# A change to a kernel

A Trainium2 kernel in Tile. Each change is traced through the code before it is run; then its result is given, and at the end why.

## The inputs

From the reference program:

~~~python
kernel_name = 'mk_adj_resnorm_d2_adj_512_871908'
def setup_inputs(seed: int = 0):
    np.random.seed(seed)
    _w = jnp.asarray
    def _rec_inputs():
        import jax
        import jax.numpy as jnp
        _gk = jax.random.key(seed)
        x = -0.001547 + 1.001 * jax.random.normal(jax.random.fold_in(_gk, 1), (128, 128, 512), jnp.float32)
        _a = jax.random.bernoulli(jax.random.fold_in(_gk, 2), 0.0625, (128, 128))
        _a = jnp.logical_or(_a, jnp.swapaxes(_a, -1, -2))
        _a = jnp.logical_or(_a, jnp.eye(128, dtype=bool))
        _af = _a.astype(jnp.float32)
        _af = _af * jax.random.uniform(jax.random.fold_in(_gk, 3), (128, 128), jnp.float32, 0.05, 0.237401)
        adj = _af
        return x, adj
    x, adj = _rec_inputs()
    def _L0_gnn_setup():
        import jax, jax.numpy as jnp
        import numpy as np
        key = jax.random.key(seed)
        k1, k2, k3, k4 = jax.random.split(key, 4)
        B, D, N = (4, 128, 512)
        scale = 1.0 / np.sqrt(2 * D)
        x = jax.random.normal(k1, (B, D, N), dtype=jnp.float32)
        W1 = jax.random.normal(k2, (D, D), dtype=jnp.float32) * scale
        W2 = jax.random.normal(k3, (D, D), dtype=jnp.float32) * scale
        b = jax.random.normal(k4, (D,), dtype=jnp.float32) * scale
        return {'x': x, 'W1': W1, 'W2': W2, 'b': b}
    _L0_gnn_all = _L0_gnn_setup()
    _L0_gnn_in = {k: v for k, v in _L0_gnn_all.items() if k in ('b', )}
    del _L0_gnn_all
    def _L1_gnn_setup():
        import jax, jax.numpy as jnp
        import numpy as np
        B, N, D, H = (16, 1025, 512, 8)
        LN_EPS = 1e-05
        def _make_mask(key, n):
            n_proto = n - 1
            adj = jax.random.bernoulli(key, 0.03, (n_proto, n_proto)).astype(jnp.float32)
            adj = jnp.clip(adj + adj.T + jnp.eye(n_proto, dtype=jnp.float32), 0.0, 1.0)
            mask = jnp.zeros((n, n), dtype=jnp.float32)
            mask = mask.at[0, :].set(1.0).at[:, 0].set(1.0)
            mask = mask.at[1:, 1:].set(adj)
            return mask
        key = jax.random.key(seed)
        ks = jax.random.split(key, 7)
        s = 1.0 / np.sqrt(D)
        return {'x': jax.random.normal(ks[0], (B, N, D), dtype=jnp.float32), 'w_qkv': jax.random.uniform(ks[1], (D, 3 * D), dtype=jnp.float32, minval=-s, maxval=s), 'w_proj': jax.random.uniform(ks[2], (D, D), dtype=jnp.float32, minval=-s, maxval=s), 'b_proj': jnp.zeros((D,), dtype=jnp.float32), 'ln_gamma': jnp.ones((D,), dtype=jnp.float32), 'ln_beta': jnp.zeros((D,), dtype=jnp.float32), 'attn_mask': _make_mask(ks[3], N)}
    _L1_gnn_all = _L1_gnn_setup()
    _L1_gnn_in = {k: v for k, v in _L1_gnn_all.items() if k in ('w_qkv', 'w_proj', 'b_proj', 'ln_gamma', 'ln_beta', )}
    del _L1_gnn_all
    return {
        "x": x,
        "adj": adj,
        "L0_gnn_b": _L0_gnn_in["b"],
        "L1_gnn_w_qkv": _L1_gnn_in["w_qkv"],
        "L1_gnn_w_proj": _L1_gnn_in["w_proj"],
        "L1_gnn_b_proj": _L1_gnn_in["b_proj"],
        "L1_gnn_ln_gamma": _L1_gnn_in["ln_gamma"],
        "L1_gnn_ln_beta": _L1_gnn_in["ln_beta"],
    }
~~~

## The kernel

This version passes the check below.

~~~python
from contextlib import ExitStack
import concourse.bass as bass
import concourse.tile as tile
from concourse import mybir
from concourse.masks import make_identity
from concourse._compat import with_exitstack
FP = mybir.dt.float32
AF = mybir.ActivationFunctionType
ALU = mybir.AluOpType
AX = mybir.AxisListType
H = 8
EPS = 1e-5
MASKED = -1e30
@with_exitstack
def tile_adj_resnorm_d2(
    ctx: ExitStack,
    tc: tile.TileContext,
    x: bass.AP,
    adj: bass.AP,
    b0: bass.AP,
    w_qkv: bass.AP,
    w_proj: bass.AP,
    b_proj: bass.AP,
    ln_gamma: bass.AP,
    ln_beta: bass.AP,
    out: bass.AP,
):
    nc = tc.nc
    B, T, D = x.shape
    P = 128
    assert T == P and D == 512 and B % 4 == 0
    G = 4
    NG = B // G
    KC = D // P
    HD = D // H
    HP = H // 2
    scale = HD ** -0.5
    const = ctx.enter_context(tc.tile_pool(name="const", bufs=1))
    xpool = ctx.enter_context(tc.tile_pool(name="xpool", bufs=7))
    group = ctx.enter_context(tc.tile_pool(name="group", bufs=2))
    work = ctx.enter_context(tc.tile_pool(name="work", bufs=2))
    small = ctx.enter_context(tc.tile_pool(name="small", bufs=4))
    ps_1 = ctx.enter_context(tc.tile_pool(name="ps_1", bufs=4, space=bass.MemoryType.PSUM))
    ps_2 = ctx.enter_context(tc.tile_pool(name="ps_2", bufs=2, space=bass.MemoryType.PSUM))
    xs, rs, qkTs, vs, xTs, es, mv0s = {}, {}, {}, {}, {}, {}, {}
    def load_x(g):
        xt = xpool.tile([P, G, D], FP, tag="xt", name=f"xt_{g}")
        nc.sync.dma_start(xt, x[g * G : (g + 1) * G].rearrange("b t d -> t b d"))
        xs[g] = xt
    adj_sb = const.tile([P, P], FP, name="adj_sb")
    nc.scalar.dma_start(adj_sb, adj)
    b0_sb = const.tile([P, 1], FP, name="b0_sb")
    nc.scalar.dma_start(b0_sb, b0.rearrange("(p o) -> p o", o=1))
    load_x(0)
    wqkv_sb = const.tile([P, KC, 3 * D], FP, name="wqkv_sb")
    for j in range(3):
        nc.scalar.dma_start(
            wqkv_sb[:, :, j * D : (j + 1) * D],
            w_qkv[:, j * D : (j + 1) * D].rearrange("(c p) f -> p c f", p=P),
        )
    wproj_sb = const.tile([P, KC, D], FP, name="wproj_sb")
    nc.scalar.dma_start(wproj_sb, w_proj.rearrange("(c p) f -> p c f", p=P))
    def rows(vec, name):
        t = const.tile([P, D], FP, name=name)
        nc.scalar.dma_start(t, bass.AP(tensor=vec.tensor, offset=vec.offset, ap=[[0, P], [1, D]]))
        return t
    bproj_sb = rows(b_proj, "bproj_sb")
    gamma_sb = rows(ln_gamma, "gamma_sb")
    beta_sb = rows(ln_beta, "beta_sb")
    ident = const.tile([P, P], FP, name="ident")
    make_identity(nc, ident)
    mhalf = const.tile([P, G], FP, name="mhalf")
    nc.vector.memset(mhalf, -0.5)
    adjT_ps = ps_1.tile([P, P], FP, tag="ps1", name="adjT_ps")
    nc.tensor.transpose(adjT_ps, adj_sb, ident)
    adjT = const.tile([P, P], FP, name="adjT")
    nc.vector.tensor_copy(adjT, adjT_ps)
    mask = const.tile([P, P], FP, name="mask")
    nc.vector.tensor_scalar(mask, adj_sb, 0.0, MASKED, op0=ALU.is_equal, op1=ALU.mult)
    mask_b = mask[:, None, :].to_broadcast([P, H, P])
    def rstd_of(mv, n, name):
        ve = small.tile([P, n], FP, tag=f"ve{n}", name=f"ve_{name}")
        nc.vector.tensor_scalar(ve, mv[:, :, 1], EPS, None, op0=ALU.add)
        r = small.tile([P, n], FP, tag=f"rstd{n}", name=f"rstd_{name}")
        nc.gpsimd.tensor_tensor(r, ve, mhalf[:, :n], op=ALU.pow)
        return r
    def stats(mv, src, name):
        st = small.tile([P, 6], FP, tag="bnst", name=f"st_{name}")
        nc.vector.bn_stats(st, src)
        nc.vector.bn_aggr(mv, st)
    def conv(b):
        g, i = divmod(b, G)
        xt = xs[g]
        if i == 0:
            rs[g] = small.tile([P, G], FP, tag="r", name=f"r_{g}")
        pa = ps_1.tile([P, D], FP, tag="ps1", name=f"pa_{b}")
        nc.tensor.matmul(pa, adjT, xt[:, i, :], start=True, stop=True)
        nc.vector.tensor_reduce(rs[g][:, i : i + 1], pa, AX.X, ALU.max)
        if i < G - 1:
            return
        r = rs.pop(g)
        nc.vector.tensor_scalar(r, r, b0_sb, 0.0, op0=ALU.add, op1=ALU.max)
        mv = small.tile([P, G, 2], FP, tag="mv0", name=f"mv0_{g}")
        for j in range(G):
            nc.vector.tensor_scalar(xt[:, j, :], xt[:, j, :], r[:, j : j + 1], None, op0=ALU.add)
            stats(mv[:, j, :], xt[:, j, :], f"0_{g}_{j}")
        mv0s[g] = mv, rstd_of(mv, G, f"0_{g}")
    def transpose_x(b):
        g, i = divmod(b, G)
        xt = xs[g]
        mv, rstd = mv0s[g]
        if i == 0:
            xTs[g] = group.tile([P, KC, G, P], FP, tag="xT", name=f"xT_{g}")
        nc.vector.tensor_scalar(
            xt[:, i, :], xt[:, i, :], mv[:, i, 0:1], rstd[:, i : i + 1],
            op0=ALU.subtract, op1=ALU.mult,
        )
        pt = ps_1.tile([P, KC, P], FP, tag="ps1", name=f"ptx_{b}")
        for c in range(KC):
            nc.tensor.transpose(pt[:, c, :], xt[:, i, c * P : (c + 1) * P], ident)
        nc.scalar.copy(xTs[g][:, :, i, :], pt)
    def qk(g, c):
        xT = xTs[g]
        if c == 0:
            qkTs[g] = group.tile([P, 2 * KC, G, P], FP, tag="qkT", name=f"qkT_{g}")
        pq = ps_1.tile([P, G, P], FP, tag="ps1", name=f"pq_{g}_{c}")
        for kc in range(KC):
            nc.tensor.matmul(
                pq, wqkv_sb[:, kc, c * P : (c + 1) * P], xT[:, kc],
                start=(kc == 0), stop=(kc == KC - 1),
            )
        if c < KC:
            nc.scalar.activation(qkTs[g][:, c], pq, AF.Copy, scale=scale)
        else:
            nc.vector.tensor_copy(qkTs[g][:, c], pq)
    def vproj(g, i):
        xT = xTs[g]
        if i == 0:
            vs[g] = group.tile([P, G, D], FP, tag="v", name=f"v_{g}")
        pv = ps_1.tile([P, D], FP, tag="ps1", name=f"pv_{g}_{i}")
        for kc in range(KC):
            nc.tensor.matmul(
                pv, xT[:, kc, i, :], wqkv_sb[:, kc, 2 * D :],
                start=(kc == 0), stop=(kc == KC - 1),
            )
        nc.scalar.copy(vs[g][:, i, :], pv)
    def scores(b):
        g, i = divmod(b, G)
        qkT = qkTs[g]
        psc = ps_2.tile([P, 2, HP, P], FP, tag="ps2", name=f"psc_{b}")
        for hp in range(HP):
            for s in range(2):
                hs = slice(s * HD, (s + 1) * HD)
                nc.tensor.matmul(
                    psc[:, s, hp, :], qkT[hs, hp, i, :], qkT[hs, KC + hp, i, :],
                    start=True, stop=True,
                )
        e = work.tile([P, H, P], FP, tag="e", name=f"e_{b}")
        nc.vector.tensor_tensor(e, psc.rearrange("p s a m -> p (s a) m"), mask_b, op=ALU.add)
        nmax = small.tile([P, H], FP, tag="nmax", name=f"nmax_{b}")
        nc.vector.tensor_reduce(nmax, e, AX.X, ALU.max, negate=True)
        sums = small.tile([P, H], FP, tag="sums", name=f"sums_{b}")
        for j in range(H):
            nc.scalar.activation(
                e[:, j, :], e[:, j, :], AF.Exp, bias=nmax[:, j : j + 1],
                accum_out=sums[:, j : j + 1],
            )
        rsum = small.tile([P, H], FP, tag="rsum", name=f"rsum_{b}")
        nc.vector.reciprocal(rsum, sums)
        nc.vector.tensor_tensor(e, e, rsum[:, :, None].to_broadcast([P, H, P]), op=ALU.mult)
        es[b] = e
    def transpose_e(b):
        e = es.pop(b)
        ppt = ps_2.tile([P, H, P], FP, tag="ps2", name=f"ppt_{b}")
        for j in range(H):
            nc.tensor.transpose(ppt[:, j, :], e[:, j, :], ident)
        eT = work.tile([P, H, P], FP, tag="eT", name=f"eT_{b}")
        nc.scalar.copy(eT, ppt)
        return eT
    def attend(b, eT):
        g, i = divmod(b, G)
        pav = ps_1.tile([P, HP, P], FP, tag="ps1", name=f"pav_{b}")
        for hp in range(HP):
            for s in range(2):
                h = 2 * hp + s
                nc.tensor.matmul(
                    pav[s * HD : (s + 1) * HD, hp, :], vs[g][:, i, h * HD : (h + 1) * HD],
                    eT[:, s * HP + hp, :], start=True, stop=True,
                )
        oT = work.tile([P, HP, P], FP, tag="oT", name=f"oT_{b}")
        nc.scalar.copy(oT, pav)
        return oT
    def project(b, oT):
        g, i = divmod(b, G)
        po = ps_1.tile([P, D], FP, tag="ps1", name=f"po_{b}")
        for c in range(KC):
            nc.tensor.matmul(
                po, oT[:, c, :], wproj_sb[:, c, :], start=(c == 0), stop=(c == KC - 1),
            )
        o = work.tile([P, D], FP, tag="o", name=f"o_{b}")
        nc.vector.tensor_tensor(o, po, bproj_sb, op=ALU.add)
        res = work.tile([P, D], FP, tag="res", name=f"res_{b}")
        nc.gpsimd.tensor_tensor(res, xs[g][:, i, :], o, op=ALU.add)
        mv = small.tile([P, 1, 2], FP, tag="mv1", name=f"mv1_{b}")
        stats(mv[:, 0, :], o, f"1_{b}")
        rstd = rstd_of(mv, 1, f"1_{b}")
        nc.vector.scalar_tensor_tensor(
            o, o, mv[:, 0, 0:1], gamma_sb, op0=ALU.subtract, op1=ALU.mult,
        )
        nc.vector.scalar_tensor_tensor(o, o, rstd, beta_sb, op0=ALU.mult, op1=ALU.add)
        y = work.tile([P, D], FP, tag="y", name=f"y_{b}", bufs=4)
        nc.vector.tensor_tensor(y, res, o, op=ALU.add)
        mv2 = small.tile([P, 1, 2], FP, tag="mv2", name=f"mv2_{b}")
        stats(mv2[:, 0, :], y, f"2_{b}")
        rstd2 = rstd_of(mv2, 1, f"2_{b}")
        nc.vector.tensor_scalar(
            y, y, mv2[:, 0, 0:1], rstd2, op0=ALU.subtract, op1=ALU.mult,
        )
        nc.sync.dma_start(out[b], y)
    A_DENSE, A_TRANS, A_CONV = 5, 9, 14
    with tc.manual_schedule(engines={mybir.EngineType.PE}):
        for s in range(-A_CONV, B):
            here, nxt = 0 <= s, 0 <= s + 1 < B
            u, t, w = s + A_DENSE, s + A_TRANS, s + A_CONV
            dense = 0 <= u < B
            if w % G == 0 and w // G + 1 < NG:
                load_x(w // G + 1)
            if here:
                eT = transpose_e(s)
            if nxt:
                scores(s + 1)
            if dense:
                qk(u // G, u % G)
            if here:
                oT = attend(s, eT)
            if dense:
                qk(u // G, KC + u % G)
            if here:
                project(s, oT)
            if dense:
                vproj(u // G, u % G)
            if 0 <= t < B:
                transpose_x(t)
            if w < B:
                conv(w)
_INS = [
    "x", "adj", "L0_gnn_b", "L1_gnn_w_qkv", "L1_gnn_w_proj", "L1_gnn_b_proj",
    "L1_gnn_ln_gamma", "L1_gnn_ln_beta",
]
def kernel(**inputs):
    import numpy as _np
    import concourse.bacc as _bacc
    import concourse.tile as _tile
    from concourse.bass_utils import run_bass_kernel_spmd as _run
    nc = _bacc.Bacc("TRN2", target_bir_lowering=False, num_devices=1)
    arrays, args = {}, []
    for name in _INS:
        a = _np.ascontiguousarray(inputs[name])
        arrays[f"in_{name}_dram"] = a
        args.append(nc.dram_tensor(f"in_{name}_dram", a.shape, mybir.dt.from_np(a.dtype), kind="ExternalInput").ap())
    args.append(nc.dram_tensor("out_dram", inputs["x"].shape, FP, kind="ExternalOutput").ap())
    with _tile.TileContext(nc) as tc:
        tile_adj_resnorm_d2(tc, *args)
    r = _run(nc, [arrays], core_ids=[0])
    return r.results[0]["out_dram"]
~~~

## The check

Each version is built for the chip and then run in the instruction-level simulator with its race detector on. The run must end, and the outputs must be finite and agree with the reference within bounds. A version can fail by a data race, a semaphore race, a deadlock, NaN or inf, wrong values, a read of memory that it has not written, or a refusal by the build. The simulator fills memory that was never written with NaN and refuses most reads of bytes that still belong to an earlier tile. Tile gives a tile its slot at its first write; tiles of one tag take their slots in the order in which the code first writes them, while other ready work may be reordered; a deadlock over slots is found when the kernel is built.

## Change 1, to the kernel above

~~~diff
--- before.py
+++ after.py
@@ -5,12 +5,16 @@
 from concourse.masks import make_identity
 from concourse._compat import with_exitstack
 FP = mybir.dt.float32
+FR = mybir.dt.float32r
+I32 = mybir.dt.int32
 AF = mybir.ActivationFunctionType
 ALU = mybir.AluOpType
 AX = mybir.AxisListType
 H = 8
 EPS = 1e-5
 MASKED = -1e30
+HIGH = -4096
+HALF = 4096.0
 @with_exitstack
 def tile_adj_resnorm_d2(
     ctx: ExitStack,
@@ -37,40 +41,25 @@
     scale = HD ** -0.5
     const = ctx.enter_context(tc.tile_pool(name="const", bufs=1))
     xpool = ctx.enter_context(tc.tile_pool(name="xpool", bufs=7))
-    group = ctx.enter_context(tc.tile_pool(name="group", bufs=2))
+    group = ctx.enter_context(tc.tile_pool(name="group", bufs=1))
     work = ctx.enter_context(tc.tile_pool(name="work", bufs=2))
     small = ctx.enter_context(tc.tile_pool(name="small", bufs=4))
+    dram = ctx.enter_context(tc.tile_pool(name="dram", bufs=16, space=bass.MemoryType.DRAM))
     ps_1 = ctx.enter_context(tc.tile_pool(name="ps_1", bufs=4, space=bass.MemoryType.PSUM))
     ps_2 = ctx.enter_context(tc.tile_pool(name="ps_2", bufs=2, space=bass.MemoryType.PSUM))
-    xs, rs, qkTs, vs, xTs, es, mv0s = {}, {}, {}, {}, {}, {}, {}
-    def load_x(g):
-        xt = xpool.tile([P, G, D], FP, tag="xt", name=f"xt_{g}")
-        nc.sync.dma_start(xt, x[g * G : (g + 1) * G].rearrange("b t d -> t b d"))
-        xs[g] = xt
+    xs, x1s, rms, pa, mv0s, pts, hs, forms = {}, {}, {}, {}, {}, {}, {}, {}
+    pps, qkTs, vs, pscs, es, ppts, eTs = {}, {}, {}, {}, {}, {}, {}
+    pavs, oTs, xbs, pos, os, mv1s, norms = {}, {}, {}, {}, {}, {}, {}
+    def load_x(b):
+        xt = xpool.tile([P, D], FP, tag="xt", name=f"xt_{b}")
+        nc.sync.dma_start(xt, x[b])
+        xs[b] = xt
     adj_sb = const.tile([P, P], FP, name="adj_sb")
     nc.scalar.dma_start(adj_sb, adj)
     b0_sb = const.tile([P, 1], FP, name="b0_sb")
     nc.scalar.dma_start(b0_sb, b0.rearrange("(p o) -> p o", o=1))
-    load_x(0)
-    wqkv_sb = const.tile([P, KC, 3 * D], FP, name="wqkv_sb")
-    for j in range(3):
-        nc.scalar.dma_start(
-            wqkv_sb[:, :, j * D : (j + 1) * D],
-            w_qkv[:, j * D : (j + 1) * D].rearrange("(c p) f -> p c f", p=P),
-        )
-    wproj_sb = const.tile([P, KC, D], FP, name="wproj_sb")
-    nc.scalar.dma_start(wproj_sb, w_proj.rearrange("(c p) f -> p c f", p=P))
-    def rows(vec, name):
-        t = const.tile([P, D], FP, name=name)
-        nc.scalar.dma_start(t, bass.AP(tensor=vec.tensor, offset=vec.offset, ap=[[0, P], [1, D]]))
-        return t
-    bproj_sb = rows(b_proj, "bproj_sb")
-    gamma_sb = rows(ln_gamma, "gamma_sb")
-    beta_sb = rows(ln_beta, "beta_sb")
     ident = const.tile([P, P], FP, name="ident")
     make_identity(nc, ident)
-    mhalf = const.tile([P, G], FP, name="mhalf")
-    nc.vector.memset(mhalf, -0.5)
     adjT_ps = ps_1.tile([P, P], FP, tag="ps1", name="adjT_ps")
     nc.tensor.transpose(adjT_ps, adj_sb, ident)
     adjT = const.tile([P, P], FP, name="adjT")
@@ -78,76 +67,150 @@
     mask = const.tile([P, P], FP, name="mask")
     nc.vector.tensor_scalar(mask, adj_sb, 0.0, MASKED, op0=ALU.is_equal, op1=ALU.mult)
     mask_b = mask[:, None, :].to_broadcast([P, H, P])
-    def rstd_of(mv, n, name):
+    w_h = const.tile([P, KC, 3 * D], FR, name="w_h")
+    w_l = const.tile([P, KC, 3 * D], FR, name="w_l")
+    w_d = const.tile([P, KC, 3 * D], FR, name="w_d")
+    raws = {}
+    def load_w(c):
+        raws[c] = work.tile([P, KC, P], FP, tag="o", bufs=5, name=f"wraw_{c}")
+        nc.sync.dma_start(raws[c], w_qkv[:, c * P : (c + 1) * P].rearrange("(c p) f -> p c f", p=P))
+    def split_w(c):
+        cs = slice(c * P, (c + 1) * P)
+        raw = raws.pop(c)
+        if c < KC:
+            nc.vector.tensor_scalar(raw, raw, scale, None, op0=ALU.mult)
+        wh = work.tile([P, KC, P], FP, tag="xh", name=f"wh_{c}")
+        nc.vector.tensor_scalar(wh.bitcast(I32), raw.bitcast(I32), HIGH, None, op0=ALU.bitwise_and)
+        nc.scalar.copy(w_h[:, :, cs], wh)
+        nc.vector.tensor_tensor(raw, raw, wh, op=ALU.subtract)
+        nc.scalar.activation(w_l[:, :, cs], raw, AF.Copy, scale=HALF)
+        nc.vector.scalar_tensor_tensor(
+            w_d[:, :, cs], wh, -1.0 / HALF, raw, op0=ALU.mult, op1=ALU.add,
+        )
+    wproj_sb = const.tile([P, KC, D], FP, name="wproj_sb")
+    nc.scalar.dma_start(wproj_sb, w_proj.rearrange("(c p) f -> p c f", p=P))
+    def row(vec):
+        return bass.AP(tensor=vec.tensor, offset=vec.offset, ap=[[0, P], [1, D]])
+    bproj_sb = const.tile([P, D], FP, name="bproj_sb")
+    nc.scalar.dma_start(bproj_sb, row(b_proj))
+    gamma_sb = const.tile([P, D], FP, name="gamma_sb")
+    nc.scalar.dma_start(gamma_sb, row(ln_gamma))
+    mhalf = const.tile([P, G], FP, name="mhalf")
+    nc.vector.memset(mhalf, -0.5)
+    def norm_of(mv, n, name):
         ve = small.tile([P, n], FP, tag=f"ve{n}", name=f"ve_{name}")
-        nc.vector.tensor_scalar(ve, mv[:, :, 1], EPS, None, op0=ALU.add)
+        nc.gpsimd.tensor_scalar(ve, mv[:, :, 1], EPS, None, op0=ALU.add)
         r = small.tile([P, n], FP, tag=f"rstd{n}", name=f"rstd_{name}")
         nc.gpsimd.tensor_tensor(r, ve, mhalf[:, :n], op=ALU.pow)
         return r
+    def shift_of(mv, r, n, name):
+        nm = small.tile([P, n], FP, tag=f"nm{n}", name=f"nm_{name}")
+        nc.gpsimd.tensor_scalar(nm, mv[:, :, 0], -1.0, None, op0=ALU.mult)
+        nc.gpsimd.tensor_tensor(nm, nm, r, op=ALU.mult)
+        return nm
     def stats(mv, src, name):
         st = small.tile([P, 6], FP, tag="bnst", name=f"st_{name}")
         nc.vector.bn_stats(st, src)
         nc.vector.bn_aggr(mv, st)
     def conv(b):
         g, i = divmod(b, G)
-        xt = xs[g]
         if i == 0:
-            rs[g] = small.tile([P, G], FP, tag="r", name=f"r_{g}")
-        pa = ps_1.tile([P, D], FP, tag="ps1", name=f"pa_{b}")
-        nc.tensor.matmul(pa, adjT, xt[:, i, :], start=True, stop=True)
-        nc.vector.tensor_reduce(rs[g][:, i : i + 1], pa, AX.X, ALU.max)
-        if i < G - 1:
+            rms[g] = small.tile([P, G], FP, tag="rm", name=f"rm_{g}")
+        pa[b] = ps_1.tile([P, D], FP, tag="ps1", name=f"pa_{b}")
+        nc.tensor.matmul(pa[b], adjT, xs[b], start=True, stop=True)
+    def conv_max(b):
+        g, i = divmod(b, G)
+        nc.vector.tensor_reduce(rms[g][:, i : i + 1], pa.pop(b), AX.X, ALU.max)
+    def relu_0(b, n):
+        g, i = divmod(b, G)
+        r = rms[g][:, i : i + n]
+        nc.gpsimd.tensor_scalar(r, r, b0_sb, 0.0, op0=ALU.add, op1=ALU.max)
+        if i == 0:
+            mv0s[g] = small.tile([P, G, 2], FP, tag="mv0", name=f"mv0_{g}")
+    def add_0(b):
+        g, i = divmod(b, G)
+        nc.scalar.activation(xs[b], xs[b], AF.Identity, bias=rms[g][:, i : i + 1])
+    def stats_0(b):
+        g, i = divmod(b, G)
+        stats(mv0s[g][:, i, :], xs[b], f"0_{b}")
+    def rstd_0(b, n):
+        g, i = divmod(b, G)
+        mv = mv0s[g][:, i : i + n, :]
+        rstd = norm_of(mv, n, f"0_{b}")
+        nm = shift_of(mv, rstd, n, f"0_{b}")
+        for k in range(n):
+            norms[b + k, 0] = rstd[:, k : k + 1], nm[:, k : k + 1]
+    def norm_0(b):
+        rstd, nm = norms.pop((b, 0))
+        nc.scalar.activation(xs[b], xs[b], AF.Identity, bias=nm, scale=rstd)
+    def keep_0(b):
+        x1s[b] = dram.tile([P, D], FP, tag="x1", name=f"x1_{b}")
+        nc.sync.dma_start(x1s[b], xs[b])
+    def transpose_x(b):
+        g, i = divmod(b, G)
+        pts[b] = ps_1.tile([P, KC, P], FP, tag="ps1", name=f"ptx_{b}")
+        xt = xs[b]
+        for c in range(KC):
+            nc.tensor.transpose(pts[b][:, c, :], xt[:, c * P : (c + 1) * P], ident)
+    def split_x(b):
+        g, i = divmod(b, G)
+        if i == 0:
+            forms[g] = [
+                group.tile([P, KC, G, P], FR, tag=f"x{n}", name=f"x{n}_{g}") for n in "hld"
+            ]
+        fh, fl, fd = (f[:, :, i, :] for f in forms[g])
+        pt = pts.pop(b)
+        xh = work.tile([P, KC, P], FP, tag="xh", name=f"xh_{b}")
+        nc.vector.tensor_scalar(xh.bitcast(I32), pt.bitcast(I32), HIGH, None, op0=ALU.bitwise_and)
+        hs[b] = fh, xh
+        nc.vector.tensor_tensor(fl, pt, xh, op=ALU.subtract)
+        nc.vector.scalar_tensor_tensor(
+            fd, fl.bitcast(FP), -HALF, xh, op0=ALU.mult, op1=ALU.add,
+        )
+    def split_high(b):
+        nc.scalar.copy(*hs.pop(b))
+    def product(key, two, terms):
+        if two:
+            pp = ps_2.tile([P, 2, D], FP, tag="ps2", name=f"pp_{key}")
+            pm, pd = pp[:, 0, :], pp[:, 1, :]
+        else:
+            pm = ps_1.tile([P, D], FP, tag="ps1", name=f"pm_{key}")
+            pd = ps_1.tile([P, D], FP, tag="ps1", name=f"pd_{key}")
+        for kc in range(KC):
+            h, l, _ = terms(kc)
+            nc.tensor.matmul(pm, *h, start=(kc == 0), stop=False)
+            nc.tensor.matmul(pm, *l, start=False, stop=(kc == KC - 1))
+        for kc in range(KC):
+            nc.tensor.matmul(pd, *terms(kc)[2], start=(kc == 0), stop=(kc == KC - 1))
+        pps[key] = pm, pd
+    def dense(g, j):
+        parts = [*zip(forms[g], (w_h, w_l, w_d))]
+        if j < G:
+            product((g, j), j % 2 == 0, lambda kc: [(f[:, kc, j, :], w[:, kc, 2 * D :]) for f, w in parts])
             return
-        r = rs.pop(g)
-        nc.vector.tensor_scalar(r, r, b0_sb, 0.0, op0=ALU.add, op1=ALU.max)
-        mv = small.tile([P, G, 2], FP, tag="mv0", name=f"mv0_{g}")
-        for j in range(G):
-            nc.vector.tensor_scalar(xt[:, j, :], xt[:, j, :], r[:, j : j + 1], None, op0=ALU.add)
-            stats(mv[:, j, :], xt[:, j, :], f"0_{g}_{j}")
-        mv0s[g] = mv, rstd_of(mv, G, f"0_{g}")
-    def transpose_x(b):
-        g, i = divmod(b, G)
-        xt = xs[g]
-        mv, rstd = mv0s[g]
-        if i == 0:
-            xTs[g] = group.tile([P, KC, G, P], FP, tag="xT", name=f"xT_{g}")
-        nc.vector.tensor_scalar(
-            xt[:, i, :], xt[:, i, :], mv[:, i, 0:1], rstd[:, i : i + 1],
-            op0=ALU.subtract, op1=ALU.mult,
-        )
-        pt = ps_1.tile([P, KC, P], FP, tag="ps1", name=f"ptx_{b}")
-        for c in range(KC):
-            nc.tensor.transpose(pt[:, c, :], xt[:, i, c * P : (c + 1) * P], ident)
-        nc.scalar.copy(xTs[g][:, :, i, :], pt)
-    def qk(g, c):
-        xT = xTs[g]
-        if c == 0:
+        c, k = divmod(j - G, 2)
+        cs = slice(k * D + c * P, k * D + (c + 1) * P)
+        product(
+            (g, j), j % 2 == 0,
+            lambda kc: [(w[:, kc, cs], f[:, kc].rearrange("p g t -> p (g t)")) for f, w in parts],
+        )
+    def dense_to(g, j):
+        if j == 0:
+            vs[g] = group.tile([P, G, D], FP, tag="v", bufs=2, name=f"v_{g}")
             qkTs[g] = group.tile([P, 2 * KC, G, P], FP, tag="qkT", name=f"qkT_{g}")
-        pq = ps_1.tile([P, G, P], FP, tag="ps1", name=f"pq_{g}_{c}")
-        for kc in range(KC):
-            nc.tensor.matmul(
-                pq, wqkv_sb[:, kc, c * P : (c + 1) * P], xT[:, kc],
-                start=(kc == 0), stop=(kc == KC - 1),
-            )
-        if c < KC:
-            nc.scalar.activation(qkTs[g][:, c], pq, AF.Copy, scale=scale)
-        else:
-            nc.vector.tensor_copy(qkTs[g][:, c], pq)
-    def vproj(g, i):
-        xT = xTs[g]
-        if i == 0:
-            vs[g] = group.tile([P, G, D], FP, tag="v", name=f"v_{g}")
-        pv = ps_1.tile([P, D], FP, tag="ps1", name=f"pv_{g}_{i}")
-        for kc in range(KC):
-            nc.tensor.matmul(
-                pv, xT[:, kc, i, :], wqkv_sb[:, kc, 2 * D :],
-                start=(kc == 0), stop=(kc == KC - 1),
-            )
-        nc.scalar.copy(vs[g][:, i, :], pv)
+        if j < G:
+            return vs[g][:, j, :]
+        c, k = divmod(j - G, 2)
+        return qkTs[g][:, k * KC + c].rearrange("p g t -> p (g t)")
+    def dense_main(g, j):
+        nc.scalar.activation(dense_to(g, j), pps[g, j][0], AF.Copy, scale=1.0 + 1.0 / HALF)
+    def dense_rest(g, j):
+        dst = dense_to(g, j) if j else vs[g][:, 0, :]
+        nc.vector.tensor_tensor(dst, dst, pps.pop((g, j))[1], op=ALU.add)
     def scores(b):
         g, i = divmod(b, G)
         qkT = qkTs[g]
-        psc = ps_2.tile([P, 2, HP, P], FP, tag="ps2", name=f"psc_{b}")
+        pscs[b] = psc = ps_2.tile([P, 2, HP, P], FP, tag="ps2", name=f"psc_{b}")
         for hp in range(HP):
             for s in range(2):
                 hs = slice(s * HD, (s + 1) * HD)
@@ -155,94 +218,179 @@
                     psc[:, s, hp, :], qkT[hs, hp, i, :], qkT[hs, KC + hp, i, :],
                     start=True, stop=True,
                 )
-        e = work.tile([P, H, P], FP, tag="e", name=f"e_{b}")
-        nc.vector.tensor_tensor(e, psc.rearrange("p s a m -> p (s a) m"), mask_b, op=ALU.add)
+    def masked(b):
+        e = work.tile([P, H, P], FP, tag="e", bufs=4, name=f"e_{b}")
+        nc.vector.tensor_tensor(
+            e, pscs.pop(b).rearrange("p s a m -> p (s a) m"), mask_b, op=ALU.add,
+        )
+        es[b] = e
+    def row_max(b):
         nmax = small.tile([P, H], FP, tag="nmax", name=f"nmax_{b}")
-        nc.vector.tensor_reduce(nmax, e, AX.X, ALU.max, negate=True)
+        nc.vector.tensor_reduce(nmax, es[b], AX.X, ALU.max, negate=True)
+        es[b] = es[b], nmax
+    def exps(b):
+        e, nmax = es[b]
         sums = small.tile([P, H], FP, tag="sums", name=f"sums_{b}")
         for j in range(H):
             nc.scalar.activation(
                 e[:, j, :], e[:, j, :], AF.Exp, bias=nmax[:, j : j + 1],
                 accum_out=sums[:, j : j + 1],
             )
-        rsum = small.tile([P, H], FP, tag="rsum", name=f"rsum_{b}")
-        nc.vector.reciprocal(rsum, sums)
-        nc.vector.tensor_tensor(e, e, rsum[:, :, None].to_broadcast([P, H, P]), op=ALU.mult)
-        es[b] = e
+        es[b] = e, sums
+    def weights(b):
+        e, sums = es[b]
+        nc.vector.reciprocal(sums, sums)
+        nc.vector.tensor_tensor(e, e, sums[:, :, None].to_broadcast([P, H, P]), op=ALU.mult)
     def transpose_e(b):
-        e = es.pop(b)
-        ppt = ps_2.tile([P, H, P], FP, tag="ps2", name=f"ppt_{b}")
+        e, _ = es.pop(b)
+        ppts[b] = ps_2.tile([P, H, P], FP, tag="ps2", name=f"ppt_{b}")
         for j in range(H):
-            nc.tensor.transpose(ppt[:, j, :], e[:, j, :], ident)
-        eT = work.tile([P, H, P], FP, tag="eT", name=f"eT_{b}")
-        nc.scalar.copy(eT, ppt)
-        return eT
-    def attend(b, eT):
-        g, i = divmod(b, G)
-        pav = ps_1.tile([P, HP, P], FP, tag="ps1", name=f"pav_{b}")
+            nc.tensor.transpose(ppts[b][:, j, :], e[:, j, :], ident)
+    def weights_T(b):
+        eTs[b] = work.tile([P, H, P], FP, tag="eT", bufs=1, name=f"eT_{b}")
+        nc.scalar.copy(eTs[b], ppts.pop(b))
+    def attend(b):
+        g, i = divmod(b, G)
+        eT = eTs.pop(b)
+        pavs[b] = ps_1.tile([P, HP, P], FP, tag="ps1", name=f"pav_{b}")
         for hp in range(HP):
             for s in range(2):
                 h = 2 * hp + s
                 nc.tensor.matmul(
-                    pav[s * HD : (s + 1) * HD, hp, :], vs[g][:, i, h * HD : (h + 1) * HD],
+                    pavs[b][s * HD : (s + 1) * HD, hp, :], vs[g][:, i, h * HD : (h + 1) * HD],
                     eT[:, s * HP + hp, :], start=True, stop=True,
                 )
-        oT = work.tile([P, HP, P], FP, tag="oT", name=f"oT_{b}")
-        nc.scalar.copy(oT, pav)
-        return oT
-    def project(b, oT):
-        g, i = divmod(b, G)
-        po = ps_1.tile([P, D], FP, tag="ps1", name=f"po_{b}")
+    def heads(b):
+        oTs[b] = work.tile([P, HP, P], FP, tag="oT", name=f"oT_{b}")
+        nc.scalar.copy(oTs[b], pavs.pop(b))
+    def residual(b):
+        xbs[b] = work.tile([P, D], FP, tag="xb", bufs=4, name=f"xb_{b}")
+        nc.sync.dma_start(xbs[b], x1s.pop(b))
+    def residual_beta(b):
+        nc.gpsimd.dma_start(xbs[b], row(ln_beta), accum_op=ALU.add)
+    def project(b):
+        oT = oTs.pop(b)
+        pos[b] = ps_1.tile([P, D], FP, tag="ps1", name=f"po_{b}")
         for c in range(KC):
             nc.tensor.matmul(
-                po, oT[:, c, :], wproj_sb[:, c, :], start=(c == 0), stop=(c == KC - 1),
+                pos[b], oT[:, c, :], wproj_sb[:, c, :], start=(c == 0), stop=(c == KC - 1),
             )
-        o = work.tile([P, D], FP, tag="o", name=f"o_{b}")
-        nc.vector.tensor_tensor(o, po, bproj_sb, op=ALU.add)
-        res = work.tile([P, D], FP, tag="res", name=f"res_{b}")
-        nc.gpsimd.tensor_tensor(res, xs[g][:, i, :], o, op=ALU.add)
-        mv = small.tile([P, 1, 2], FP, tag="mv1", name=f"mv1_{b}")
-        stats(mv[:, 0, :], o, f"1_{b}")
-        rstd = rstd_of(mv, 1, f"1_{b}")
+    def projected(b):
+        os[b] = work.tile([P, D], FP, tag="o", bufs=5, name=f"o_{b}")
+        nc.vector.tensor_tensor(os[b], pos.pop(b), bproj_sb, op=ALU.add)
+        nc.gpsimd.dma_start(xbs[b], os[b], accum_op=ALU.add)
+    def stats_1(b):
+        mv1s[b] = small.tile([P, 1, 2], FP, tag="mv1", name=f"mv1_{b}")
+        stats(mv1s[b][:, 0, :], os[b], f"1_{b}")
+        norms[b, 1] = norm_of(mv1s[b], 1, f"1_{b}")
+    def norm_1(b):
+        o = os[b]
         nc.vector.scalar_tensor_tensor(
-            o, o, mv[:, 0, 0:1], gamma_sb, op0=ALU.subtract, op1=ALU.mult,
-        )
-        nc.vector.scalar_tensor_tensor(o, o, rstd, beta_sb, op0=ALU.mult, op1=ALU.add)
-        y = work.tile([P, D], FP, tag="y", name=f"y_{b}", bufs=4)
-        nc.vector.tensor_tensor(y, res, o, op=ALU.add)
-        mv2 = small.tile([P, 1, 2], FP, tag="mv2", name=f"mv2_{b}")
-        stats(mv2[:, 0, :], y, f"2_{b}")
-        rstd2 = rstd_of(mv2, 1, f"2_{b}")
-        nc.vector.tensor_scalar(
-            y, y, mv2[:, 0, 0:1], rstd2, op0=ALU.subtract, op1=ALU.mult,
-        )
-        nc.sync.dma_start(out[b], y)
-    A_DENSE, A_TRANS, A_CONV = 5, 9, 14
-    with tc.manual_schedule(engines={mybir.EngineType.PE}):
-        for s in range(-A_CONV, B):
-            here, nxt = 0 <= s, 0 <= s + 1 < B
-            u, t, w = s + A_DENSE, s + A_TRANS, s + A_CONV
-            dense = 0 <= u < B
-            if w % G == 0 and w // G + 1 < NG:
-                load_x(w // G + 1)
-            if here:
-                eT = transpose_e(s)
-            if nxt:
-                scores(s + 1)
-            if dense:
-                qk(u // G, u % G)
-            if here:
-                oT = attend(s, eT)
-            if dense:
-                qk(u // G, KC + u % G)
-            if here:
-                project(s, oT)
-            if dense:
-                vproj(u // G, u % G)
-            if 0 <= t < B:
-                transpose_x(t)
-            if w < B:
-                conv(w)
+            o, o, mv1s.pop(b)[:, 0, 0:1], gamma_sb, op0=ALU.subtract, op1=ALU.mult,
+        )
+        nc.vector.scalar_tensor_tensor(
+            o, o, norms.pop((b, 1)), xbs.pop(b), op0=ALU.mult, op1=ALU.add,
+        )
+    def stats_2(b):
+        mv = small.tile([P, 1, 2], FP, tag="mv2", name=f"mv2_{b}")
+        stats(mv[:, 0, :], os[b], f"2_{b}")
+        rstd = norm_of(mv, 1, f"2_{b}")
+        norms[b, 2] = rstd, shift_of(mv, rstd, 1, f"2_{b}")
+    def norm_2(b):
+        o = os.pop(b)
+        rstd, nm = norms.pop((b, 2))
+        nc.scalar.activation(o, o, AF.Identity, bias=nm, scale=rstd)
+        nc.sync.dma_start(out[b], o)
+    plan = []
+    def at(place, f, *a):
+        plan.append((place, len(plan), f, a))
+    CHUNK, DENSE, STEP = 2.8, 33.9, 7.85
+    PERIOD = DENSE + G * STEP
+    def normed(b, u, v, w, z):
+        at(u, stats_1, b)
+        at(v, norm_1, b)
+        at(w, stats_2, b)
+        at(z, norm_2, b)
+    def attention(g, t):
+        for i in range(G):
+            u = t + (STEP if g < NG else 5.6) * i
+            now, last, nxt, far = (
+                (lambda place, f, *a, k=k: at(u + place, f, (g + k) * G + i, *a))
+                if 0 <= g + k < NG else (lambda *a: None)
+                for k in (0, -1, 1, 2)
+            )
+            last((-3.4 if g < NG else -1.2) if i else 0.0, transpose_e)
+            last((-2.3 if g < NG else -0.1) if i else 1.1, weights_T)
+            now(1.4 if i else 2.3, scores)
+            now(2.6 if i else 3.4, masked)
+            now(3.5, row_max)
+            now(6.3, exps)
+            if g >= 0:
+                nxt(2.5 if i else 1.0, transpose_x)
+                nxt(3.0 if i else 1.5, split_x)
+                nxt(4.6, split_high)
+            if g >= -1:
+                far(-20.0, load_x)
+                far((1.3, 2.9, 2.9, 4.9)[i], conv)
+                far((2.2, 3.8, 3.8, 5.8)[i], conv_max)
+            last(3.5, attend)
+            last(4.4, heads)
+            last(5.4, project)
+            last(8.8, projected)
+            last(-12.0, residual)
+            last(-8.0, residual_beta)
+            if NG - 1 <= g:
+                normed((g - 1) * G + i, u + 8.9, u + 10.4, u + 12.0, u + 14.5)
+                now(10.0, weights)
+    def dense_phase(g, t):
+        for j in range(3 * KC):
+            u = t + CHUNK * j
+            at(u, dense, g, j)
+            at(u + 1.9, dense_main, g, j)
+            at(u + CHUNK, dense_rest, g, j)
+        if g + 1 < NG:
+            b = (g + 1) * G
+            at(t - 1.0, relu_0, b, G)
+            for i in range(G):
+                at(t + 0.6 + 1.3 * i, add_0, b + i)
+                at(t + 1.3 + 1.3 * i, stats_0, b + i)
+            at(t + 6.5, rstd_0, b, G)
+            for i in range(G):
+                at(t + 9.0 + 1.0 * i, norm_0, b + i)
+                at(t + 10.0 + 1.0 * i, keep_0, b + i)
+        for i in range(G):
+            if g > 0:
+                at(t + 6.0 + 3.0 * i, weights, (g - 1) * G + i)
+            if g > 1:
+                u = t + 10.0 + 5.0 * i
+                normed((g - 2) * G + i, u, u + 2.0, u + 3.5, u + 6.0)
+    for b in range(G):
+        at(-100, load_x, b)
+        u = -90 + 4 * b
+        at(u, conv, b)
+        at(u + 1, conv_max, b)
+        at(u + 2, relu_0, b, 1)
+        at(u + 3, add_0, b)
+        at(u + 5, stats_0, b)
+        at(u + 6, rstd_0, b, 1)
+        at(u + 9, norm_0, b)
+        at(u + 10, keep_0, b)
+        at(u + 13, transpose_x, b)
+        at(u + 14, split_x, b)
+        at(u + 15, split_high, b)
+    places = [-85 + 4 * n if n < KC else -12 + CHUNK * n for n in range(3 * KC)]
+    columns = [*range(2 * KC, 3 * KC)] + [k * KC + c for c in range(KC) for k in range(2)]
+    for n, c in enumerate(columns):
+        at(places[n - 5] + 0.1 if n >= 5 else -99, load_w, c)
+        at(places[n], split_w, c)
+    for g in range(-1, NG):
+        attention(g, PERIOD * g + DENSE)
+        if g >= 0:
+            dense_phase(g, PERIOD * g)
+    attention(NG, PERIOD * NG + 2)
+    with tc.manual_schedule(engines=None):
+        for _, _, f, a in sorted(plan, key=lambda p: p[:2]):
+            f(*a)
 _INS = [
     "x", "adj", "L0_gnn_b", "L1_gnn_w_qkv", "L1_gnn_w_proj", "L1_gnn_b_proj",
     "L1_gnn_ln_gamma", "L1_gnn_ln_beta",
~~~

### Trace

1. Hunks, in order.
- Header: adds `FR`, `I32`, `HIGH`, `HALF`.
- Pools: `group` drops to bufs 1; a DRAM pool of 16 is added; the dicts change; `load_x` becomes one `[P, D]` tile per item, tag `xt`, 7 slots.
- Weights: `w_h`, `w_l`, `w_d` replace `wqkv_sb`; raw blocks share tag `o` (5 slots), and `wh` uses tag `xh` (2).
- Norm helpers: moved to gpsimd, plus `shift_of`.
- conv, norm and transpose are cut into small functions; x goes to DRAM in `x1` and returns in `xb`.
- `split_x`, `product`, `dense*`: three float32r products, in one ps_2 tile or two ps_1 tiles.
- Attention is cut up: `e` 4 slots, `eT` 1, `xb` 4.
- Loop: replaced by a sorted `plan`, with `manual_schedule(engines=None)`.

2. Space, in bytes per partition.
- const: four 512 tiles 2048, w_h/l/d 3*24576 = 73728, wproj 8192, bproj and gamma 4096, two tiny tiles at 32 each: 88128.
- xpool: 7*2048 = 14336.
- group: three forms 24576, v 2*8192, qkT 16384: 57344.
- work: o 10240, xh 4096, e 16384, eT 4096, oT 4096, xb 8192: 47104.
- small: 13 tags * 4 * 32 = 1664.
The sum is 208576, against about 208 KiB = 212992 in the Trainium skill's SBUF page. It fits with about 4,200 to spare. PSUM is 4 + 2*2 = 8 banks, exactly full.

3. Does the split product equal x·w? Let x = xh+xl and w = wh+wl. `w_l` holds 4096·wl, `w_d` holds wl − wh/4096, `fd` holds xh − 4096·xl. The main group is xh·wh + 4096·xl·wl, copied with scale 1+1/4096. The rest is xh·wl − xh·wh/4096 − 4096·xl·wl + xl·wh. The sum is xh·wh + xh·wl + xl·wh + xl·wl, which is complete. `raw` is already w − wh when `w_d` reads it. HIGH clears 12 bits, so the high parts are short, and rounding in the d forms touches only a term of size 2^-12. The q scale 0.125 enters `raw` for `c < KC`, the q columns. Values hold.

4. Operands. Every matmul operand of the dense products is written as FR: `w_h` and `fh` by a scalar copy, the others directly. `split_x` reads PSUM once per instruction (`pt` with `xh`), and `fd` reads two SBUF tensors that both start at partition 0. The mask is a bitwise op on I32 views. The gpsimd ops (`relu_0`, `norm_of`, `shift_of`) touch SBUF only. DMAs with `accum_op` are issued from gpsimd, which the Trainium skill's DMA page requires. No illegal operand is seen.

5. PSUM accumulation: could pm's start clear pd's bits? pm and pd are separate 2 KiB banks, whether as halves of `pp` or as two tiles. pm opens at kc 0 and stops on the l term of kc 3. No clash.

6. Weight order. Column blocks 8..11 (v) split at −85..−73, then n=4 at −0.8, up to n=11 at 18.8. `dense(0,4)` sits at 11.2 and reads column 0 (n=4); `dense(0,11)` at 30.8 reads n=11. `load_w` n≥5 sits just after `split_w` n−5, so five `o` slots suffice. The last load is at 4.9, long before the first `projected`.

7. x slots. PERIOD is 65.3. In `attention(g)`, with t its start, group g+2 loads at t−20, −12.15, −4.3, +3.55, while group g+1 holds four tiles. The fourth load needs the slot of item 0 of g+1, whose last reader is `transpose_x` at t+1.0: earlier. First trip, g=−1: group 1 loads from −51.4, and group 0 was transposed by −65. Closed.

8. Single-slot groups. Forms of g+1 are first written at t+1.5 = 35.4 after the start of dense g, whose last product is at 30.8. All splits end by 62.05, before the next dense at 65.3. qkT of g is last read by `scores` at 58.85; its rewrite starts after 65.3. v has two slots: v_{g+1} needs v_{g−1}, which is last read in `attention(g)`. Good.

9. e, sums, eT. `transpose_e` of group g−1 item i is at u−3.4 (0.0 for i=0), before `masked` at u+2.6 (3.4). sums of g−1 are consumed by `weights` in dense g, before `exps` of g. For the last group `now(10.0, weights)` runs; its i=3 is at 67.45, and its transpose in `attention(NG)` is later. eT: attend at 3.5, next `weights_T` at 5.55, or 5.5 in the last phase. All earlier than reuse.

10. xb and o. Residuals of group g sit at 21.9, 29.75, 37.6, 45.45 after dense g+1 starts; `norm_1` of g−1 frees slots at 12, 17, 22, 27. At the tail, residuals are at 55.3, 60.9, 66.5, 72.1 and releases at 44.3, 52.15, 60.0, 67.85. o: `norm_2` at 16..31 precedes the next `projected` at 42.7; at the tail it lags one item by less than a step. DRAM `x1`: three groups live at once, 12 tiles.

11. PSUM slots. Even j of dense holds one ps_2 for 2.8; psc and ppt intervals leave at most two live. ps_1: po lives u+5.4 to 8.8, pav 3.5 to 4.4, plus one ptx and one pa; never above four, and the last po frees at dense+0.95, before j=1 takes two at 2.8. Each slot's releaser stands earlier in the plan, so in-order queues form no cycle.

12. Is every value emitted before its reader? `conv_max` i=3 at 63.25, `relu_0` at 64.3; `norm_0` to 12, `keep_0` to 13, `transpose_x` from 34.9; `dense_rest` j=11 at 33.6, `scores` at 36.2. `weights` of NG−1 occurs once. The key sets in `norms` are each written once and popped once, and the lambdas run at once, so `u` is current.

13. Accumulating DMAs. xb gets x1, then beta, then o. The DMA page warns that the same queue does not order the two accumulates and that a semaphore must. Tile tracks writes to `xbs[b]` and emits waits on completion; `norm_1` overwriting `os[b]` follows the DMA's read by the same tracking. The result is x + beta + o, then plus the scaled norm: the old y.

14. Weighing: no fault was found. The riskiest access is the pair of accumulates into `xbs[b]`, closed by the write-after-write tracking on `nc.gpsimd.dma_start(xbs[b], os[b], accum_op=ALU.add)`. Residual doubt lies in builder rules for float32r and in the full memory. The forecast is a pass.

Verdict before the run: it passes the check (chance of passing: 77 in 100).

### Result

The version passed the check. It also gave the right result on a Trainium2 chip.

## Why change 1 passed

A near version deadlocked:

~~~text
DeadlockException: Deadlock detected!
Tile wraw_6_265 (needed by I-266, InstDMACopy from kernel.py::76) is waiting for a slot of tag 'o' of pool 'work' (bufs=5); all of that tag's slots are held by wraw_0_122, wraw_1_259, wraw_2_263, wraw_4_257, wraw_5_261.
If the tiles on a line above must be live at the same time, raise bufs= for their tag or give some of them another tag.
  line 409, in kernel: with _tile.TileContext(nc) as tc:
~~~

From that version to this one:

~~~diff
--- before.py
+++ after.py
@@ -375,12 +375,13 @@
         at(u + 6, rstd_0, b, 1)
         at(u + 9, norm_0, b)
-        at(-20 + b, keep_0, b)
+        at(u + 10, keep_0, b)
         at(u + 13, transpose_x, b)
         at(u + 14, split_x, b)
         at(u + 15, split_high, b)
-    for n, c in enumerate([*range(2 * KC, 3 * KC)] + [k * KC + c for c in range(KC) for k in range(2)]):
-        v = n < KC
-        at(-99 if n < 5 else -60, load_w, c)
-        at(-85 + 4 * n if v else -12 + CHUNK * n, split_w, c)
+    places = [-85 + 4 * n if n < KC else -12 + CHUNK * n for n in range(3 * KC)]
+    columns = [*range(2 * KC, 3 * KC)] + [k * KC + c for c in range(KC) for k in range(2)]
+    for n, c in enumerate(columns):
+        at(places[n - 5] + 0.1 if n >= 5 else -99, load_w, c)
+        at(places[n], split_w, c)
     for g in range(-1, NG):
         attention(g, PERIOD * g + DENSE)
~~~

The tightest place is tag `o` of pool `work`: twelve raw weight blocks share five slots, all loaded by `nc.sync.dma_start`. The line that keeps it right is `at(places[n - 5] + 0.1 if n >= 5 else -99, load_w, c)`: each later load stands just after the split that frees its slot. For n = 9 that is −0.7, after the split of n = 4 at −0.8.

The near version put every n >= 5 load at −60. By then the splits of n = 0 to 3 (−85 to −73) had freed four slots, so n = 5 to 8 took them beside n = 4. Those are columns 0, 4, 1, 5 and 2, exactly the holders in the message; n = 9 is column 6, `wraw_6`, the waiter.

Its slot needed `split_w` at −0.8, a run of vector and scalar instructions that starts on vector. Ahead of that on vector stands group 1's `conv_max` (first at −29.2), whose `load_x` (from −51.4) sits on sync behind the stuck load. This loop is the likely one; the message prints only the slot wait. The rule comes from the code and message: with `manual_schedule(engines=None)`, a load issued before its slot's release must not block what that release needs. The `keep_0` move is not needed to explain this message, but by the code it mends a second loop: at −20, `keep_0` of item 0 stood on sync behind group 1's fourth `load_x` (−27.85), which needs item 0's `xt` slot.

The trace in hindsight. Step 6 decided it: it pairs each later `load_w` with the split five places earlier and recounts correctly (−0.8, 18.8, 4.9). It does not spell out the sync queue blocking, but the order it states excludes it.

Step 10 is false where it says that at the tail `norm_2` "lags one item by less than a step". From `projected` at 8.8 to `norm_2` at 14.5 is 5.7; that is below 7.85 in `attention(NG - 1)` but above the 5.6 step of `attention(NG)`. It does no harm: two live tiles fit five `o` slots.

The pass settles step 14's doubts on float32r rules and space at build; the separately stated chip result settles the numbers there.

To carry over. When loads into a shared tag are placed by hand on an in-order queue, check for each load that the instruction releasing its slot stands earlier in the plan, and that nothing this release waits for is queued behind the load.
